# A change to a kernel

A Trainium2 kernel in raw Bass. Each change is traced through the code before it is run; then its result is given, and at the end why.

## The inputs

The reference program's inputs, by name, type and shape:

~~~text
L0_attn_x: float32 [8, 2048, 512]
L0_attn_log_A: float32 [512, 64]
L0_attn_B_param: float32 [512, 64]
L0_attn_C: float32 [512, 64]
L0_attn_D: float32 [512]
L0_ffn_ln_g: float32 [512]
L0_ffn_ln_b: float32 [512]
L0_ffn_w_qkv_l: float32 [512, 1536]
L0_ffn_w_out_l: float32 [512, 512]
L0_ffn_null_q: float32 [512]
L0_ffn_rt_q: float32 [1, 512]
L0_ffn_rt_kv: float32 [1, 512]
L0_ffn_rms_g: float32 [512]
L0_ffn_w_q_h: float32 [512, 512]
L0_ffn_w_kv_h: float32 [512, 8, 128]
L0_ffn_null_kv: float32 [2, 8, 64]
L0_ffn_w_out_h: float32 [512, 512]
~~~

## The kernel

This version passes the check below. Parts that the changes do not touch are left out, as marked.

~~~python
from contextlib import ExitStack
import numpy as np
import concourse.bass as bass
import concourse.mybir as mybir
F32 = mybir.dt.float32
I32 = mybir.dt.int32
U32 = mybir.dt.uint32
BF16 = mybir.dt.bfloat16
F32R = mybir.dt.float32r
ALU = mybir.AluOpType
ACT = mybir.ActivationFunctionType
AX_X = mybir.AxisListType.X
P = 128
BATCH, SEQ, DIM, STATE = 8, 2048, 512, 64
HEADS, DH = 8, 64
HDH = HEADS * DH
QKV = 3 * HDH
WIN = 64
PAIRS = HEADS // 2
CHUNK = P
NCH = SEQ // CHUNK
TILES = BATCH * NCH
# ... lines 23 to 26 left out
NQ, NKV = 512, 1024
K_EFF_Q, K_EFF_KV = 576.0, 1152.0
CPAIRS = DIM // 2
SUB = 16
SPAIRS = SUB // 2
NSUB = DIM // SUB
SUBS_PER_GROUP = P // SUB
KPAD = 2 * CHUNK - 1
def open_tensors(nc, ctx, dtype=F32):
    def sb(name, shape, dt=dtype):
        return ctx.enter_context(nc.sbuf_tensor(name, shape, dt))
    def ps(name, shape, dt=dtype):
        return ctx.enter_context(nc.psum_tensor(name, shape, dt))
    def sem(name):
        return ctx.enter_context(nc.semaphore(name))
    return sb, ps, sem
def spread(ap, *dims):
    return bass.AP(tensor=ap.tensor, offset=ap.offset, ap=[list(ap.ap[0])] + [list(d) for d in dims])
def wait(eng, sem, value):
    if not isinstance(value, int) or value > 0:
        eng.wait_ge(sem, value)
# ... lines 48 to 57 left out
def prepare_phase(nc, x, log_A, B_param, C, D, keep, kpad, first_group, first_in, new_sem, spent):
# ... lines 59 to 61 left out
    with ExitStack() as ctx:
        sb, ps, _ = open_tensors(nc, ctx)
        def sem(name):
            spent["prepare"].append(new_sem(name))
            return spent["prepare"][-1]
# ... lines 67 to 93 left out
        taps_made = sem("taps_made")
        taps_kept = sem("taps_kept")
# ... lines 96 to 101 left out
        ident, steps = keep["ident"], keep["steps"]
        with nc.Block() as block:
# ... lines 104 to 120 left out
            def _(pool):
                nc.gpsimd.memset(ident[:, :], 0.0).then_inc(ident_made, 1)
                pool.wait_ge(ident_made, 1)
                nc.gpsimd.affine_select(out=ident[:, :], in_=ident[:, :], compare_op=ALU.not_equal, fill=1.0,
                                        base=0, pattern=[[-1, P]], channel_multiplier=1).then_inc(ident_made, 1)
                nc.gpsimd.iota(steps[:, :], pattern=[[1, CHUNK + 1]], base=0, channel_multiplier=0,
                               allow_small_or_imprecise_dtypes=True).then_inc(iota_made, 1)
# ... lines 128 to 130 left out
            def _(pe):
                pe.wait_ge(par_in, 64)
                pe.wait_ge(ident_made, 2)
                for n in range(3):
                    for h in range(2):
                        last = nc.tensor.transpose(ps_t[:, n, h, :], raw[:, n, h, :], ident[:, :])
                last.then_inc(par_turned, 1)
                pe.wait_ge(cb_made, 1)
# ... lines 139 to 145 stand in the diff
                                                    start=True, stop=True)
                        last.then_inc(taps_made, 1)
                each(pe, NSUB // 2, taps_of_two)
                pe.wait_ge(taps_kept, NSUB)
# ... lines 150 to 153 left out
            def _(act):
# ... lines 155 to 157 left out
                nc.scalar.activation(abar[:, :], ea[:, :], ACT.Exp, scale=-DT).then_inc(rates, 1)
                act.wait_ge(dve, 3)
# ... lines 160 to 166 stand in the diff
                                scale=keep["log_abar"][:, columns((s2 * 2 + par) * SPAIRS + q, 1)])
                        last.then_inc(powers_made, 1)
# ... lines 169 to 210 left out
    def step(ins):
        nonlocal n
        n += 1
        ins.then_inc(chain, 1)
        v.wait_ge(chain, n)
# ... lines 216 to 218 left out
    step(nc.vector.scalar_tensor_tensor(out=tmp[:, :], in0=tmp[:, :], scalar=0.25, in1=tmp[:, :],
                                        op0=ALU.mult, op1=ALU.mult))
    step(nc.vector.tensor_tensor(tmp2[:, :], bn[:, :, 2], bn[:, :, 5], ALU.add))
    step(nc.vector.scalar_tensor_tensor(out=tmp[:, :], in0=tmp2[:, :], scalar=1.0 / (2 * half), in1=tmp[:, :],
                                        op0=ALU.mult, op1=ALU.add))
# ... lines 224 to 230 left out
def conv_phase(nc, x, keep, kpad, x2, first_group, first_in, new_sem, spent):
    COLS = NCH * BATCH
# ... lines 233 to 235 left out
    with ExitStack() as ctx:
        sb, ps, _ = open_tensors(nc, ctx)
        def sem(name):
            spent["convolution"].append(new_sem(name))
            return spent["convolution"][-1]
# ... lines 241 to 272 left out
        with nc.Block() as block:
# ... lines 274 to 299 left out
            def _(v):
                HALF = SUB // 2
# ... lines 302 to 321 left out
                def step(g, sub, it, par, g_next, sub_next, ahead=True):
                    if ahead:
                        scan(it + 1, 1 - par)
                    for h in range(2):
                        v.wait_ge(y_made, it * 4 + 2 * h + 2)
                        if g_next is not None:
                            normalise(g_next, sub_next, it + 2, par, h)
                        for f in BANKS[2 * h:2 * h + 2]:
                            add_y(g, sub, f)
# ... lines 331 to 434 left out
                        last = nc.tensor.matmul(ps_tail[:, q, :], powers_back[:, q, :], keep["ident"][:, :],
                                                start=True, stop=True)
# ... lines 437 to 482 left out
        sb, ps, sem = open_tensors(nc, ctx)
# ... lines 484 to 494 left out
        cols_in, raw_in, rest_in, made, hi_made, dve = (sem(f"lw_{n}") for n in "cols_in raw_in rest_in made hi dve".split())
# ... lines 496 to 499 left out
        parts = ((slice(0, HDH), g_q), (slice(HDH, QKV), g_col))
# ... lines 501 to 553 left out
                nc.vector.tensor_reduce(rt_mean[:, :], w["rt"][:, :, :], AX_X, ALU.add).then_inc(dve, 1)
# ... lines 555 to 558 left out
                    last = nc.vector.tensor_scalar(w["rt"][:, r], w["rt"][:, r], rt_mean[:, r:r + 1], None, ALU.subtract)
                last.then_inc(dve, 1)
                v.wait_ge(made, ROW)
                nc.vector.tensor_tensor(w["row"][:, :], ps_row[:, :], null_row[:, :], ALU.add).then_inc(dve, 1)
# ... lines 563 to 575 left out
ROUTES = 2
ROWS = ROUTES * BATCH
QB, KVB = NQ // P, NKV // P
RING = 8
GT = 4
FIRST = 8
LOOK = 5
STAT_AT = ((0, 1), (2,), (3, 4), (5,))
SLOTS = 6
# ... lines 585 to 587 left out
def product(nc, out, left, right, first=True, last=True):
    (lh, ll), (rh, rl) = left, right
# ... lines 590 to 603 stand in the diff
        square_all = sb("l_square", [P, 3, FIRST])
        root_all = sb("l_root", [P, 3, FIRST])
        newton_all = sb("l_newton", [P, 3, FIRST])
        xn = sb("l_xn", [P, DIM])
        dot_out = sb("l_dot_out", [P, DIM])
        dots = sb("l_dots", [P, ROUTES, PER_SEQ])
# ... lines 610 to 617 stand in the diff
        s_t = dot_out[:, ROUTES * P:2 * ROUTES * P].rearrange("p (r t) -> p r t", r=ROUTES)
# ... lines 619 to 622 left out
        val = sb("l_val", [P, RING, HDH])
# ... lines 624 to 626 left out
        total = sb("l_total", [P, 2, 2, PAIRS])
# ... lines 628 to 635 left out
        ps_a = ps("l_ps_a", [P, 512])
        ps_b = ps("l_ps_b", [P, 512])
        ps_c = ps("l_ps_c", [P, 512])
        ps_d = ps("l_ps_d", [P, 512])
        sum_all = ps_d[:, 0:ROUTES], ps_a[:, 0:ROUTES]
# ... lines 641 to 651 stand in the diff
        res_out = [sem(f"l_res_out{i}") for i in range(2)]
# ... lines 653 to 662 left out
        ident = keep["ident"]
        LO, HI = slice(0, WIN), slice(WIN, P)
# ... lines 665 to 676 left out
        def units(j):
# ... lines 678 to 686 left out
        def done(n):
            return min(n, TILES) if isinstance(n, int) else n
        def steps(eng, body, between=None, looped=LOOK):
            def always(k):
                return True
            for g in range(NCH):
                body(g, g, lambda k, g=g: g - k >= 0, 0)
            with eng.Fori(1, looped) as b:
                for j in range(NCH):
                    body(b * NCH + j, j, always, b)
            for g in range(looped * NCH, LOOK * NCH):
                body(g, g % NCH, always, g // NCH)
            if between is not None:
                between()
            with eng.Fori(LOOK, BATCH - 1) as b:
                for j in range(NCH):
                    body(b * NCH + j, j, always, b, True)
            for g in range(TILES - NCH, TILES + 11):
                body(g, g % NCH, lambda k, g=g: 0 <= g - k < TILES, g // NCH, True)
# ... lines 706 to 725 left out
        with nc.Block() as block:
# ... lines 727 to 766 left out
            def _(pe):
# ... lines 768 to 836 left out
                def between():
# ... lines 838 to 848 left out
                    pe.wait_ge(r_handed, MAX_KEPT)
                    pe.wait_ge(blocks_made, BLOCKS)
                def sum_over_blocks(to, kind, n):
                    ready, made = (counted, count_made) if kind == "bit" else (exp_made_r, total_made)
                    wait(pe, ready, n + 1)
                    nc.tensor.matmul(to, blocks[:, :], sums, start=True, stop=True).then_inc(made, 1)
                def sum_taken(kind, n):
                    if kind == "bit":
# ... lines 857 to 864 stand in the diff
                    if live(10):
                        wait(pe, o_kept, g - 9)
                        wait(pe, xt_kept, done(g + 1))
                        if not live(0):
                            wait(pe, side_kept, done(g - 8))
# ... lines 870 to 872 left out
                        last.then_inc(out_made, 1)
# ... lines 874 to 881 stand in the diff
                        if live(7):
                            scores_ready(g, j)
                        unit(ps_a, units(j)[1], u2_made)
# ... lines 885 to 899 left out
                    if live(8):
# ... lines 901 to 906 left out
                        wait(pe, u2_kept, done(g - 2))
                        turn_main(ps_a, t, 1, main1_made)
                    if live(3):
                        wait(pe, o_kept, g - 8)
# ... lines 911 to 913 left out
                        transpose_x(g + 1, j + 1)
# ... lines 915 to 920 stand in the diff
                if kind == "v":
                    return val[:, (group * GT + n) % RING, :]
# ... lines 923 to 1014 left out
            def _(v):
# ... lines 1016 to 1033 left out
                    def step(ins):
                        nonlocal done
                        done += 1
                        ins.then_inc(stat_step, 1)
                        v.wait_ge(stat_step, at + done)
# ... lines 1039 to 1068 left out
                    nc.vector.scalar_tensor_tensor(out=keep["rms_scale"][:, one], in0=root[:, 2, :],
                                                   scalar=float(np.float32(DIM ** 0.5)), in1=root[:, 0, :],
                                                   op0=ALU.mult, op1=ALU.mult)
# ... lines 1072 to 1080 left out
                        nc.vector.tensor_tensor_reduce(dot_out[:, :], x_tile, w["rt"][:, r], 1.0, 0.0,
                                                       ALU.mult, ALU.add, to[r]).then_inc(dot_step, 1)
# ... lines 1083 to 1096 left out
                def step(ins, at=None):
                    nonlocal r_steps
                    r_steps += 1
                    ins.then_inc(r_step, 1)
                    v.wait_ge(r_step, r_steps if at is None else at + r_steps)
# ... lines 1102 to 1132 left out
                def between():
# ... lines 1134 to 1138 left out
                    nc.vector.tensor_tensor(s_all, s_all, spread(keep["rstd2"][:, :], [0, ROUTES], [1, TILES]),
                                            ALU.mult).then_inc(r_handed, 1)
                    v.wait_ge(r_turned, S_TURNED)
                    step(nc.vector.tensor_copy(s_t, ps_a[:, 0:ROUTES * P].rearrange("p (r t) -> p r t", r=ROUTES)))
                    nc.vector.tensor_reduce(part_max, s_t, AX_X, ALU.max).then_inc(r_handed, 1)
                    v.wait_ge(r_turned, MAX_TURNED)
                    step(nc.vector.tensor_reduce(row_max[:, :], ps_a[0:ROUTES, 2 * P:3 * P].rearrange("r (b t) -> r b t", t=NCH),
                                                 AX_X, ALU.max))
                    nc.vector.tensor_copy(row_wide[:, :].rearrange("r (b t) -> r b t", t=NCH),
# ... lines 1148 to 1158 stand in the diff
                        new_gap(at)
                    elif kind == "last":
                        new_a(n)
                        last_gap()
                    elif kind == "scores":
                        nc.vector.memset(cut[:, :], 0)
                        step(nc.vector.memset(bit, 1 << BIG_BIT))
                        v.wait_ge(scores_made, 1)
# ... lines 1167 to 1180 left out
                def keep_side(j):
                    for rows, at, cut in ((LO, slice(WIN, P), j == NCH - 1), (HI, slice(0, WIN), j == 0)):
                        to = pt_side[rows, :, :, at]
# ... lines 1184 to 1188 left out
                def body(g, j, live, b, routing=False):
# ... lines 1190 to 1239 left out
                    if not routing:
# ... lines 1241 to 1243 left out
                        if j % GT == 0 and not (isinstance(g, int) and g == 0):
                            squares(b * PER_SEQ + (j // GT * SLOTS + FIRST - SLOTS), SLOTS, bn[:, (j // GT - 1) % 2],
# ... lines 1246 to 1251 stand in the diff
                by_seq = blocks[:, :].rearrange("p (b t) -> p b t", t=NCH)
                nc.gpsimd.memset(blocks[:, :], 1.0).then_inc(blocks_made, 1)
                pool.wait_ge(blocks_made, 1)
                nc.gpsimd.affine_select(out=by_seq, in_=by_seq, compare_op=ALU.is_ge, fill=0.0, base=0,
                                        pattern=[[-NCH, BATCH], [0, NCH]], channel_multiplier=1).then_inc(blocks_made, 1)
                pool.wait_ge(blocks_made, 2)
                nc.gpsimd.affine_select(out=by_seq, in_=by_seq, compare_op=ALU.is_ge, fill=0.0, base=NCH - 1,
                                        pattern=[[NCH, BATCH], [0, NCH]], channel_multiplier=-1).then_inc(blocks_made, 1)
                pool.wait_ge(zeroed, ZEROED)
                def body(g, j, live, b, routing=False):
                    if live(9):
                        at = (j - 9) % 2
                        wait(pool, xres_in[at], (g - j) * 8 + 16 * ((j - 9) // 2 + 1))
                        if isinstance(g, int) and g < NCH:
                            wait(pool, dot_step, late_dots_before(j - 1) + 2)
                        elif not routing and j == 0:
                            wait(pool, dot_step, b * (2 * PER_SEQ) + 2 * FIRST)
                        nc.gpsimd.tensor_tensor(xres[:, at, :], xres[:, at, :], w["row"][:, :], ALU.add).then_inc(x_plus, 1)
                    if live(7):
                        t = (j - 7) % NCH
                        wait(pool, inv_made, g - 6)
                        for h in range(2):
# ... lines 1274 to 1280 stand in the diff
    raw_kv = sb("hw_raw_kv", [P, KC, HEADS, 2, DH])
    raw_parts = sb("hw_raw_parts", [P, 2, KC, HDH])
# ... lines 1283 to 1297 left out
        for row, src in ((w["null_v"][:, :], null_kv[1]), (w["null_row"][:, :], null_q)):
            sp.dma_start(row, bass.AP(tensor=src.tensor, offset=src.offset,
                                      ap=[[0, P], [1, DIM]])).then_inc(loaded, 16)
    def on_gpsimd(pool):
# ... lines 1302 to 1315 left out
        nc.gpsimd.tensor_tensor(w["null_k"][DH:P, :, 0], raw_null[DH:P, :], null_hi[DH:P, :].bitcast(F32),
                                ALU.subtract).then_inc(lo_made, 1)
        pool.wait_ge(lo_made, 4)
    def on_scalar(act):
# ... lines 1320 to 1322 left out
        act.wait_ge(scaled, 3 * KC + 1)
        nc.scalar.activation(w["q_hi"][:, :, :], raw_q[:, :, :], ACT.Identity).then_inc(hi_made, 1)
# ... lines 1325 to 1374 stand in the diff
            def _(sp):
# ... lines 1376 to 1413 stand in the diff
                        pe.wait_ge(what_moved, r2 * 2 + par + 1)
                        wait(pe, list_kept, r2 * 2)
# ... lines 1416 to 1418 left out
                        last.then_inc(list_made, 1)
                each(pe, ROWS // 2, lists_of_two)
# ... lines 1421 to 1427 stand in the diff
                        wait(act, list_made, r2 * 2)
                        nc.scalar.activation(row_what[par][:, :, :, :],
                                             what[:, columns(row * NCH, NCH), :, :], ACT.Identity).then_inc(what_moved, 1)
                    for par in range(2):
                        row = r2 * 2 + par
                        act.wait_ge(list_made, row + 1)
                        nc.scalar.activation(listed[:, columns(row, 1), :, :].rearrange("p o w h -> p (o w h)"),
                                             ps_list[par][:, 0:PARTS * HI], ACT.Identity).then_inc(list_kept, 1)
                each(act, ROWS // 2, lists_of_two)
            @block.vector
            def _(v):
                done = 0
                def step(ins):
                    nonlocal done
# ... lines 1442 to 1509 stand in the diff
                        nc.vector.tensor_tensor(one_hot[par][:, :, :],
                                                spread(column[:, columns((r2 * 2 + par) * NCH, NCH)], [1, NCH], [0, P]),
# ... lines 1512 to 1517 stand in the diff
                                             total_no[:, :, :].rearrange("p (r b) h -> p r b h", r=ROUTES),
                                             spread(first_token[:, :], [0, ROUTES], [1, BATCH], [0, HI]), ALU.add))
                for n, name in enumerate(("factor", "mean", "scale")):
                    step(nc.vector.tensor_tensor(lists[name][:, :, :], listed[:, :, 2 + 3 * n, :], listed[:, :, 3 + 3 * n, :],
                                                 ALU.add))
                    step(nc.vector.tensor_tensor(lists[name][:, :, :], lists[name][:, :, :], listed[:, :, 4 + 3 * n, :],
# ... lines 1524 to 1530 stand in the diff
    ROWT = GT * GROUPS
    KVG = GROUPS - 1
    KT = NKV // P
    SLOTS = 4
    STEPS = QB * HEADS
    LAST = BATCH * QB - 1
    HALF = KT // 2
    with ExitStack() as ctx:
        sb, ps, sem = open_tensors(nc, ctx)
# ... lines 1540 to 1545 left out
        xt_hi = [sb("h_xt_hi0", rows_shape, F32R), nc.alloc_sbuf_tensor_at("h_xt_hi1", rows_shape, F32R, offset=at_prob)]
        xt_lo = [sb("h_xt_lo0", rows_shape, F32R), nc.alloc_sbuf_tensor_at("h_xt_lo1", rows_shape, F32R, offset=at_probs_t)]
# ... lines 1548 to 1554 stand in the diff
        null_gap = sb("h_null_gap", [P, 2, HEADS])
# ... lines 1556 to 1576 left out
        ident = keep["ident"]
# ... lines 1578 to 1960 left out
def ssm_then_routed_attention(nc, x, log_A, B_param, C, D, ln_g, ln_b, w_qkv, w_out, null_q, rt_q, rt_kv,
                              rms_g, w_q_h, w_kv_h, null_kv, w_out_h, out):
    kpad = nc.dram_tensor("taps_padded", (DIM, KPAD), F32, kind="Internal").ap()
    x2 = nc.dram_tensor("x2", (BATCH, SEQ, DIM), F32, kind="Internal").ap()
    with ExitStack() as whole:
        sb, _, _ = open_tensors(nc, whole)
        keep = {"ident": sb("ident", [P, P]), "steps": sb("steps", [P, P + 1])}
        with ExitStack() as convolution:
# ... lines 1969 to 1974 left out
            prepare_phase(nc, x, log_A, B_param, C, D, keep, kpad, first_group, first_in, new_sem, spent)
            conv_phase(nc, x, keep, kpad, x2, first_group, first_in, new_sem, spent)
        sb, _, _ = open_tensors(nc, whole)
# ... lines 1978 to 2001 stand in the diff
_OUT = (BATCH, SEQ, DIM)
# ... lines 2003 to 2016 left out
~~~

## The check

Each version is built for the chip and then run in the instruction-level simulator with its race detector on. The run must end, and the outputs must be finite and agree with the reference within bounds. A version can fail by a data race, a semaphore race, a deadlock, NaN or inf, wrong values, a read of memory that it has not written, or a refusal by the build. The simulator fills memory that was never written with NaN and refuses most reads of bytes that still belong to an earlier tile. The race detector takes semaphore waits and drains, with what follows from them, as order. Queue order serves between TensorE's matmuls and transposes, except in the row-tile case below; on another engine it does not order a compute instruction's write after an earlier compute instruction's read, whatever the distance. It also counts as data races, when nothing orders them, two engines on one PSUM bank and 32-partition quadrant, reads included; two matmuls from different row tiles of one tiling mode into one bank and quadrant; and two Pool instructions in which different Q7 cores both read or both write the same 16 partitions, the cores being counted from each operand's start partition. A wait on an engine's compute instruction covers its earlier compute instructions. Most reads of SBUF or PSUM bytes last written under another tensor's name are refused, padding included.

## Change 1, to the kernel above

~~~diff
--- before.py
+++ after.py
@@ -139,7 +139,7 @@
                 def taps_of_two(s2):
                     for par in range(2):
                         pe.wait_ge(powers_made, s2 * 2 + par + 1)
-                        wait(pe, taps_kept, s2 * 2 + par)
+                        wait(pe, taps_kept, s2 * 2 + par - 1)
                         for q in range(SPAIRS):
                             last = nc.tensor.matmul(ps_taps[par][:, 2 * q:2 * q + 2], powers[par][:, q, :],
                                                     cb_two[:, columns((s2 * 2 + par) * SPAIRS + q, 1), :],
@@ -160,7 +160,7 @@
                 act.wait_ge(iota_made, 1)
                 def powers_of_two(s2):
                     for par in range(2):
-                        wait(act, taps_made, s2 * 2)
+                        wait(act, taps_made, s2 * 2 + par - 1)
                         for q in range(SPAIRS):
                             last = nc.scalar.activation(
                                 powers[par][:, q, :], steps[:, 0:CHUNK], ACT.Exp,
@@ -590,14 +590,25 @@
     nc.tensor.matmul(out, lh, rh, start=first, stop=False)
     nc.tensor.matmul(out, lh, rl, start=False, stop=False)
     return nc.tensor.matmul(out, ll, rh, start=False, stop=last)
-def light_phase(nc, x2, out, w, keep, s_all, cut):
+COLS = ROWS * NCH
+PARTS = 2 + 3 * 3
+def place_tables(ahead, rt, s_all):
+    units = [ahead[:, n // 2, n % 2 * COLS:(n % 2 + 1) * COLS] for n in range(2 * SLOTS)]
+    t = dict(zip(("over_c", "equal_c", "count", "offset", "place", "chosen", "place_i", "block_i", "rest",
+                  "token_row", "token_tile"), units))
+    t["place_i"], t["block_i"] = t["place_i"].bitcast(I32), t["block_i"].bitcast(I32)
+    t["ones"], t["before"] = units[11][:, 0:P], units[11][:, P:2 * P]
+    t["column"], t["block_no"], t["score_c"] = rt[:, 0, 0:COLS], rt[:, 0, COLS:2 * COLS], s_all.rearrange("p r t -> p (r t)")
+    t["parts"] = ahead[:, 0:3, :].rearrange("p s n -> p (s n)").bitcast(BF16)[:, 0:COLS * PARTS].rearrange(
+        "p (c m) -> p c m", m=PARTS)
+    return t
+def light_phase(nc, x2, out, w, keep, s_all, cut, ahead, tables):
     assert FIRST + LOOK * PER_SEQ == TILES and FIRST <= 2 * SLOTS
     x2_t = x2.rearrange("b (c p) d -> (b c) p d", p=P)
     out_t = out.rearrange("b (c p) d -> (b c) p d", p=P)
     with ExitStack() as ctx:
         sb, ps, sem = open_tensors(nc, ctx)
         xin = sb("l_xin", [P, 2, DIM])
-        ahead = sb("l_ahead", [P, SLOTS, DIM])
         xres = sb("l_xres", [P, 2, DIM])
         bn = sb("l_bn", [P, 2, SLOTS, 6])
         dev_var = sb("l_dev_var", [P, 2, FIRST])
@@ -610,8 +621,9 @@
         blocks = sb("l_blocks", [P, P])
         row_wide = sb("l_row_wide", [ROUTES, P])
         row_max = sb("l_row_max", [ROUTES, BATCH])
-        small = sb("l_small", [P, 6, ROUTES])
-        part_max, s_max, neg_a, top, sums, log_sum = (small[:, n] for n in range(6))
+        small = sb("l_small", [P, 7, ROUTES])
+        part_max, s_max, neg_a, top, sums, log_sum, take = (small[:, n] for n in range(7))
+        room = sb("l_room", [P, ROWS])
         whole = sb("l_whole", [P, 3, ROUTES], U32)
         bit, cand, gain = (whole[:, n] for n in range(3))
         gap = dot_out[:, 0:ROUTES * P].rearrange("p (r t) -> p r t", r=ROUTES)
@@ -641,11 +653,12 @@
         x_in = [sem(f"l_x_in{i}") for i in range(2)]
         ahead_in = [sem(f"l_ahead_in{i}") for i in range(SLOTS)]
         first_in = sem("l_first_in")
-        (blocks_made, r_handed, r_turned, gap_made, exp_made_r, total_made, log_made, scores_made, counted, count_made, r_step) = (
+        (blocks_made, tables_made, r_handed, r_turned, gap_made, exp_made_r, total_made, log_made, scores_made, counted, count_made, r_step) = (
             sem("l_r_" + n) for n in
-            "blocks handed turned gap exp total log scores counted count step".split())
-        S_SCALED, MAX_MADE, MAX_WIDE, MAX_KEPT = range(1, 5)
-        S_TURNED, MAX_TURNED, MAX_SPREAD = range(1, 4)
+            "blocks tables handed turned gap exp total log scores counted count step".split())
+        S_SCALED, MAX_MADE, MAX_WIDE, MAX_KEPT, MASKS_MADE, MASKS_KEPT, CHOSEN_MADE, PLACES_KEPT = range(1, 9)
+        S_TURNED, MAX_TURNED, MAX_SPREAD, MASKS_TURNED, TIES_COUNTED, PLACES_COUNTED = range(1, 7)
+        TABLES = 5
         BLOCKS = 3
         LOG_K = [float(np.float32(np.log(np.float32(k)))) for k in (K_EFF_Q, K_EFF_KV)]
         xres_in = [sem(f"l_xres_in{i}") for i in range(2)]
@@ -857,8 +870,34 @@
                         wait(pe, r_step, bit_kept(n))
                     else:
                         wait(pe, log_made, n + 1)
+                def free_banks(g):
+                    wait(pe, u3_kept, done(g - 2))
+                    wait(pe, o_kept, g - 8)
+                    wait(pe, main1_kept, g - 7)
+                def turn_masks(g):
+                    pe.wait_ge(r_handed, MASKS_MADE)
+                    free_banks(g)
+                    for to, src in ((ps_d[:, 0:COLS], gap), (ps_d[:, COLS:2 * COLS], s_t), (ps_a[:, 0:COLS], s_all)):
+                        for r in range(ROUTES):
+                            last = nc.tensor.transpose(to[:, r * P:(r + 1) * P], src[:, r, :], ident[:, :])
+                    last.then_inc(r_turned, 1)
+                def count_ties(g):
+                    pe.wait_ge(r_handed, MASKS_KEPT)
+                    pe.wait_ge(tables_made, TABLES)
+                    free_banks(g)
+                    nc.tensor.matmul(ps_d[:, 0:COLS], tables["before"], tables["equal_c"], start=True, stop=True)
+                    nc.tensor.matmul(ps_d[:, COLS:2 * COLS], tables["ones"], tables["equal_c"], start=True, stop=True)
+                    nc.tensor.matmul(ps_a[:, 0:COLS], tables["ones"], tables["over_c"], start=True,
+                                     stop=True).then_inc(r_turned, 1)
+                def count_places(g):
+                    pe.wait_ge(r_handed, CHOSEN_MADE)
+                    free_banks(g)
+                    nc.tensor.matmul(ps_d[:, 0:COLS], tables["before"], tables["chosen"], start=True, stop=True)
+                    nc.tensor.matmul(ps_d[:, COLS:2 * COLS], tables["ones"], tables["chosen"], start=True,
+                                     stop=True).then_inc(r_turned, 1)
                 def body(g, j, live, b, routing=False):
                     tasks = [t for t in rounds(g, j, b) if t[0] != "scores"] if routing else []
+                    late = g - TILES if isinstance(g, int) else -1
                     if live(4):
                         wait(pe, main0_kept, g - 8)
                         first_unit(g, j)
@@ -874,8 +913,10 @@
                     if tasks:
                         wait(pe, u3_kept, done(g - 3))
                         sum_over_blocks(sum_all[0], *tasks[0])
-                    elif routing and live(3):
+                    elif late == 0:
                         sum_taken("bit", BIG_BIT - 1)
+                    elif late in (2, 3, 4):
+                        pe.wait_ge(r_handed, (MASKS_KEPT, CHOSEN_MADE, PLACES_KEPT)[late - 2])
                     if live(3):
                         wait(pe, main1_kept, g - 8)
                         wait(pe, xt_kept, done(g + 1))
@@ -915,6 +956,12 @@
                     if len(tasks) > 1:
                         wait(pe, main1_kept, g - 7)
                         sum_over_blocks(sum_all[1], *tasks[1])
+                    if late == 1:
+                        turn_masks(g)
+                    if late == 2:
+                        count_ties(g)
+                    if late == 3:
+                        count_places(g)
                 steps(pe, body, between)
             def unit_target(what):
                 kind, n, group = what
@@ -1148,11 +1195,94 @@
                                           spread(row_max[:, :], [1, BATCH], [0, NCH])).then_inc(r_handed, 1)
                     v.wait_ge(r_turned, MAX_SPREAD)
                     nc.vector.tensor_copy(s_max, ps_a[:, 3 * P:3 * P + ROUTES]).then_inc(r_handed, 1)
+                    for r, k in enumerate((NQ, NKV)):
+                        nc.vector.memset(take[:, r:r + 1], float(k))
                     for r in range(ROUTES):
                         last = nc.vector.memset(neg_a[:, r:r + 1],
                                                 float(np.float32(np.log(np.float32(SEQ))) - np.float32(LOG_K[r])))
                     step(last)
                     new_gap()
+                def make_masks():
+                    for r in range(ROUTES):
+                        nc.vector.tensor_scalar(s_t[:, r, :], s_all[:, r, :], cut[:, r:r + 1].bitcast(F32), None, ALU.is_equal)
+                        last = nc.vector.tensor_scalar(gap[:, r, :], s_all[:, r, :], cut[:, r:r + 1].bitcast(F32), None,
+                                                       ALU.is_gt)
+                    last.then_inc(r_handed, 1)
+                def keep_masks():
+                    v.wait_ge(r_turned, MASKS_TURNED)
+                    nc.vector.tensor_copy(tables["over_c"], ps_d[:, 0:COLS])
+                    nc.vector.tensor_copy(tables["equal_c"], ps_d[:, COLS:2 * COLS])
+                    nc.vector.tensor_copy(tables["score_c"], ps_a[:, 0:COLS]).then_inc(r_handed, 1)
+                def by_row(a):
+                    return a.rearrange("p (r t) -> p r t", t=NCH)
+                def add_tiles_before():
+                    place, count, offset = (tables[n] for n in ("place", "count", "offset"))
+                    counts, offsets = by_row(count), by_row(offset)
+                    step(nc.vector.memset(offsets[:, :, 0:1], 0.0))
+                    for t in range(1, NCH):
+                        step(nc.vector.tensor_tensor(offsets[:, :, t], offsets[:, :, t - 1], counts[:, :, t - 1], ALU.add))
+                    step(nc.vector.tensor_tensor(place, place, offset, ALU.add))
+                def choose():
+                    place, chosen, over_c, equal_c = (tables[n] for n in ("place", "chosen", "over_c", "equal_c"))
+                    v.wait_ge(r_turned, TIES_COUNTED)
+                    nc.vector.tensor_copy(place, ps_d[:, 0:COLS])
+                    nc.vector.tensor_copy(tables["count"], ps_d[:, COLS:2 * COLS])
+                    step(nc.vector.tensor_reduce(room[:, :], by_row(ps_a[:, 0:COLS]), AX_X, ALU.add))
+                    step(nc.vector.tensor_tensor(room[:, :].rearrange("p (r b) -> p r b", b=BATCH),
+                                                 spread(take, [1, ROUTES], [0, BATCH]),
+                                                 room[:, :].rearrange("p (r b) -> p r b", b=BATCH), ALU.subtract))
+                    add_tiles_before()
+                    step(nc.vector.tensor_tensor(by_row(chosen), by_row(place), spread(room[:, :], [1, ROWS], [0, NCH]),
+                                                 ALU.is_lt))
+                    step(nc.vector.tensor_tensor(chosen, chosen, equal_c, ALU.mult))
+                    nc.vector.tensor_tensor(chosen, chosen, over_c, ALU.add).then_inc(r_handed, 1)
+                def keep_places():
+                    v.wait_ge(r_turned, PLACES_COUNTED)
+                    nc.vector.tensor_copy(tables["place"], ps_d[:, 0:COLS])
+                    nc.vector.tensor_copy(tables["count"], ps_d[:, COLS:2 * COLS]).then_inc(r_handed, 1)
+                    v.wait_ge(r_handed, PLACES_KEPT)
+                    add_tiles_before()
+                def make_columns():
+                    place_i, block_i, column = (tables[n] for n in ("place_i", "block_i", "column"))
+                    step(nc.vector.tensor_copy(place_i, tables["place"]))
+                    step(nc.vector.tensor_scalar(block_i, place_i, P.bit_length() - 1, None, ALU.logical_shift_right))
+                    step(nc.vector.tensor_scalar(place_i, place_i, P - 1, None, ALU.bitwise_and))
+                    step(nc.vector.tensor_copy(tables["block_no"], block_i))
+                    step(nc.vector.tensor_copy(column, place_i))
+                    step(nc.vector.scalar_tensor_tensor(out=column, in0=column, scalar=1.0, in1=tables["chosen"],
+                                                        op0=ALU.add, op1=ALU.mult))
+                    step(nc.vector.tensor_scalar(column, column, -1.0, None, ALU.add))
+                def token_parts():
+                    v.wait_ge(tables_made, TABLES)
+                    step(nc.vector.tensor_copy(tables["parts"][:, :, 0], tables["token_row"]))
+                    step(nc.vector.tensor_copy(tables["parts"][:, :, 1], tables["token_tile"]))
+                def value_parts(n):
+                    def by_route(a):
+                        return a.rearrange("p (r c) -> p r c", r=ROUTES)
+                    rest, parts = tables["rest"], tables["parts"]
+                    value = tables["score_c"] if n == 0 else spread(keep[("mean2", "rms_scale")[n - 1]][:, :],
+                                                                    [0, ROUTES], [1, TILES])
+                    left = rest if n == 0 else by_route(rest)
+                    for m in range(3):
+                        part = parts[:, :, 2 + 3 * n + m]
+                        part = part if n == 0 else by_route(part)
+                        step(nc.vector.tensor_copy(part, value if m == 0 else left))
+                        if m < 2:
+                            step(nc.vector.tensor_tensor(left, value if m == 0 else left, part, ALU.subtract))
+                def late_routing(n):
+                    if n == 0:
+                        make_masks()
+                    elif n == 1:
+                        keep_masks()
+                    elif n == 2:
+                        choose()
+                    elif n == 3:
+                        keep_places()
+                    elif n == 4:
+                        make_columns()
+                        token_parts()
+                    elif n < 8:
+                        value_parts(n - 5)
                 def do_task(kind, n, at):
                     if kind == "round":
                         new_a(n, at)
@@ -1246,6 +1376,8 @@
                                     b * (STAT_STEPS * NCH // GT) + j // GT * STAT_STEPS)
                     if len(tasks) > 1:
                         do_task(*tasks[1], at)
+                    if isinstance(g, int) and g >= TILES:
+                        late_routing(g - TILES)
                 steps(v, body, between)
             @block.gpsimd
             def _(pool):
@@ -1274,7 +1406,18 @@
                             mine = prob[t % 2][:, h, :, :]
                             nc.gpsimd.tensor_tensor(mine, mine, spread(inv[:, t % 2, h, :], [1, PAIRS], [0, WIN + P]),
                                                     ALU.mult).then_inc(p_normed, 1)
-                steps(pool, body)
+                def make_tables():
+                    pool.wait_ge(dot_step, 2 * TILES)
+                    for a, pattern, mult in ((tables["token_row"], [[0, COLS]], 1),
+                                             (tables["token_tile"], [[0, ROWS], [1, NCH]], 0)):
+                        nc.gpsimd.iota(a, pattern=pattern, base=0, channel_multiplier=mult,
+                                       allow_small_or_imprecise_dtypes=True).then_inc(tables_made, 1)
+                    nc.gpsimd.memset(tables["ones"], 1.0).then_inc(tables_made, 1)
+                    nc.gpsimd.memset(tables["before"], 1.0).then_inc(tables_made, 1)
+                    pool.wait_ge(tables_made, 4)
+                    nc.gpsimd.affine_select(out=tables["before"], in_=tables["before"], compare_op=ALU.is_ge, fill=0.0, base=-1,
+                                            pattern=[[1, P]], channel_multiplier=-1).then_inc(tables_made, 1)
+                steps(pool, body, make_tables)
 def heavy_weights(nc, ctx, rms_g, w_q, w_kv, null_kv, w_out, null_q, w):
     sb, _, sem = open_tensors(nc, ctx)
     raw_q = sb("hw_raw_q", [P, KC, HDH])
@@ -1325,50 +1468,22 @@
         nc.scalar.activation(w["k_hi"][:, :, :], raw_parts[:, 0], ACT.Identity).then_inc(hi_made, 1)
         nc.scalar.activation(w["v_hi"][:, :, :], raw_parts[:, 1], ACT.Identity).then_inc(hi_made, 1)
     return on_sync, on_gpsimd, on_scalar
-def routing_phase(nc, score, cut, keep, lists, weights):
-    COLS = ROWS * NCH
+def routing_phase(nc, tables, keep, lists, weights):
     HI = max(QB, KVB)
-    PARTS = 2 + 3 * 3
     with ExitStack() as ctx:
         sb, ps, sem = open_tensors(nc, ctx)
-        ones = sb("r_ones", [P, P])
-        before = sb("r_before", [P, P])
-        take = sb("r_take", [P, ROUTES])
-        over = sb("r_over", [P, ROUTES, P])
-        equal = sb("r_equal", [P, ROUTES, P])
-        over_c = sb("r_over_c", [P, ROUTES, BATCH, NCH])
-        equal_c = sb("r_equal_c", [P, ROUTES, BATCH, NCH])
-        score_c = sb("r_score_c", [P, COLS])
-        count = sb("r_count", [P, ROWS, NCH])
-        offset = sb("r_offset", [P, ROWS, NCH])
-        place = sb("r_place", [P, COLS])
-        place_i = sb("r_place_i", [P, COLS], I32)
-        block_i = sb("r_block_i", [P, COLS], I32)
-        room = sb("r_room", [P, ROWS])
-        chosen = sb("r_chosen", [P, COLS])
-        column = sb("r_column", [P, COLS])
-        block_no = sb("r_block_no", [P, COLS])
-        token_row = sb("r_token_row", [P, COLS])
-        token_tile = sb("r_token_tile", [P, COLS])
         first_token = sb("r_first_token", [P, BATCH])
         total_no = sb("r_total_no", [P, ROWS, HI])
         in_block = sb("r_in_block", [P, COLS, HI], BF16)
-        rest = sb("r_rest", [P, COLS])
-        parts = sb("r_parts", [P, COLS, PARTS], BF16)
         what = sb("r_what", [P, COLS, PARTS, HI], BF16)
         row_what = [sb(f"r_row_what{i}", [P, NCH, PARTS, HI], BF16) for i in range(2)]
         one_hot = [sb(f"r_one_hot{i}", [P, NCH, P], BF16) for i in range(2)]
         listed = sb("r_listed", [P, ROWS, PARTS, HI])
-        ps_turn = ps("r_ps_turn", [P, 4, P])
-        ps_back = ps("r_ps_back", [P, 3, ROUTES, P])
-        ps_before = ps("r_ps_before", [P, 512])
         ps_list = [ps(f"r_ps_list{i}", [P, 512]) for i in range(2)]
-        MASKS_TURNED, TIES_COUNTED, PLACES_COUNTED = range(1, 4)
-        MASKS_MADE, TIES_IN, CHOSEN_IN, WHAT_MADE = range(1, 5)
-        (made, turned, handed, dve, what_moved, hot_made, list_made, list_kept) = (
-            sem("r_" + n) for n in "made turned handed dve what_moved hot_made list_made list_kept".split())
-        ident, steps = keep["ident"], keep["steps"]
-        MADE = 8
+        made, what_made, dve, what_moved, hot_made, list_made, list_kept = (
+            sem("r_" + n) for n in "made what_made dve what_moved hot_made list_made list_kept".split())
+        steps = keep["steps"]
+        column, block_no, parts = tables["column"], tables["block_no"], tables["parts"]
         load_weights, combine_weights, round_weights = heavy_weights(nc, ctx, *weights)
         with nc.Block() as block:
             @block.sync
@@ -1376,38 +1491,11 @@
                 load_weights(sp)
             @block.gpsimd
             def _(pool):
-                nc.gpsimd.memset(ones[:, :], 1.0).then_inc(made, 1)
-                nc.gpsimd.memset(before[:, :], 1.0).then_inc(made, 1)
-                for a, pattern, mult in ((token_row, [[0, COLS]], 1), (token_tile, [[0, ROWS], [1, NCH]], 0),
-                                         (first_token, [[SEQ, BATCH]], 0)):
-                    nc.gpsimd.iota(a[:, :], pattern=pattern, base=0, channel_multiplier=mult,
-                                   allow_small_or_imprecise_dtypes=True).then_inc(made, 1)
-                for r, k in enumerate((NQ, NKV)):
-                    nc.gpsimd.memset(take[:, r:r + 1], float(k)).then_inc(made, 1)
-                pool.wait_ge(made, MADE - 1)
-                nc.gpsimd.affine_select(out=before[:, :], in_=before[:, :], compare_op=ALU.is_ge, fill=0.0, base=-1,
-                                        pattern=[[1, P]], channel_multiplier=-1).then_inc(made, 1)
+                nc.gpsimd.iota(first_token[:, :], pattern=[[SEQ, BATCH]], base=0, channel_multiplier=0,
+                               allow_small_or_imprecise_dtypes=True).then_inc(made, 1)
                 combine_weights(pool)
             @block.tensor
             def _(pe):
-                pe.wait_ge(made, MADE)
-                pe.wait_ge(handed, MASKS_MADE)
-                for n, src in enumerate((over, equal, score)):
-                    for r in range(ROUTES):
-                        last = nc.tensor.transpose(ps_back[:, n, r, :], src[:, r, :], ident[:, :])
-                last.then_inc(turned, 1)
-                pe.wait_ge(handed, TIES_IN)
-                nc.tensor.matmul(ps_before[:, 0:COLS], before[:, :], equal_c[:, :, :, :].rearrange("p r b t -> p (r b t)"),
-                                 start=True, stop=True)
-                nc.tensor.matmul(ps_turn[:, 0:2, :].rearrange("p a t -> p (a t)"), ones[:, :],
-                                 equal_c[:, :, :, :].rearrange("p r b t -> p (r b t)"), start=True, stop=True)
-                nc.tensor.matmul(ps_turn[:, 2:4, :].rearrange("p a t -> p (a t)"), ones[:, :],
-                                 over_c[:, :, :, :].rearrange("p r b t -> p (r b t)"), start=True,
-                                 stop=True).then_inc(turned, 1)
-                pe.wait_ge(handed, CHOSEN_IN)
-                nc.tensor.matmul(ps_before[:, 0:COLS], before[:, :], chosen[:, :], start=True, stop=True)
-                nc.tensor.matmul(ps_turn[:, 0:2, :].rearrange("p a t -> p (a t)"), ones[:, :], chosen[:, :],
-                                 start=True, stop=True).then_inc(turned, 1)
                 def lists_of_two(r2):
                     for par in range(2):
                         pe.wait_ge(hot_made, r2 * 2 + par + 1)
@@ -1421,7 +1509,7 @@
             @block.scalar
             def _(act):
                 round_weights(act)
-                act.wait_ge(handed, WHAT_MADE)
+                act.wait_ge(what_made, 1)
                 def lists_of_two(r2):
                     for par in range(2):
                         row = r2 * 2 + par
@@ -1442,68 +1530,12 @@
                     done += 1
                     ins.then_inc(dve, 1)
                     v.wait_ge(dve, done)
-                v.wait_ge(made, MADE)
-                for r in range(ROUTES):
-                    nc.vector.tensor_scalar(equal[:, r, :], score[:, r, :], cut[:, r:r + 1].bitcast(F32), None, ALU.is_equal)
-                    last = nc.vector.tensor_scalar(over[:, r, :], score[:, r, :], cut[:, r:r + 1].bitcast(F32), None,
-                                                   ALU.is_gt)
-                last.then_inc(handed, 1)
-                v.wait_ge(turned, MASKS_TURNED)
-                nc.vector.tensor_copy(over_c[:, :, :, :].rearrange("p r b t -> p r (b t)"), ps_back[:, 0])
-                nc.vector.tensor_copy(equal_c[:, :, :, :].rearrange("p r b t -> p r (b t)"), ps_back[:, 1]).then_inc(handed, 1)
-                step(nc.vector.tensor_copy(score_c[:, :].rearrange("p (r c) -> p r c", r=ROUTES), ps_back[:, 2]))
-                def tiles_before():
-                    step(nc.vector.tensor_copy(count[:, :, :].rearrange("p r t -> p (r t)"),
-                                               ps_turn[:, 0:2, :].rearrange("p a t -> p (a t)")))
-                    step(nc.vector.memset(offset[:, :, 0:1], 0.0))
-                    for t in range(1, NCH):
-                        step(nc.vector.tensor_tensor(offset[:, :, t], offset[:, :, t - 1], count[:, :, t - 1], ALU.add))
-                    step(nc.vector.tensor_tensor(place[:, :], ps_before[:, 0:COLS],
-                                                 offset[:, :, :].rearrange("p r t -> p (r t)"), ALU.add))
-                v.wait_ge(turned, TIES_COUNTED)
-                step(nc.vector.tensor_reduce(room[:, :], ps_turn[:, 2:4, :].rearrange("p a (b t) -> p (a b) t", t=NCH), AX_X,
-                                             ALU.add))
-                step(nc.vector.tensor_tensor(room[:, :].rearrange("p (r b) -> p r b", b=BATCH),
-                                             spread(take[:, :], [1, ROUTES], [0, BATCH]),
-                                             room[:, :].rearrange("p (r b) -> p r b", b=BATCH), ALU.subtract))
-                tiles_before()
-                step(nc.vector.tensor_tensor(chosen[:, :].rearrange("p (r t) -> p r t", t=NCH),
-                                             place[:, :].rearrange("p (r t) -> p r t", t=NCH),
-                                             spread(room[:, :], [1, ROWS], [0, NCH]), ALU.is_lt))
-                step(nc.vector.tensor_tensor(chosen[:, :], chosen[:, :],
-                                             equal_c[:, :, :, :].rearrange("p r b t -> p (r b t)"), ALU.mult))
-                step(nc.vector.tensor_tensor(chosen[:, :], chosen[:, :],
-                                             over_c[:, :, :, :].rearrange("p r b t -> p (r b t)"), ALU.add))
-                nc.vector.memset(offset[:, :, 0:1], 0.0).then_inc(handed, 1)
-                v.wait_ge(turned, PLACES_COUNTED)
-                tiles_before()
-                step(nc.vector.tensor_copy(place_i[:, :], place[:, :]))
-                step(nc.vector.tensor_scalar(block_i[:, :], place_i[:, :], P.bit_length() - 1, None, ALU.logical_shift_right))
-                step(nc.vector.tensor_scalar(place_i[:, :], place_i[:, :], P - 1, None, ALU.bitwise_and))
-                step(nc.vector.tensor_copy(block_no[:, :], block_i[:, :]))
-                step(nc.vector.tensor_copy(column[:, :], place_i[:, :]))
-                step(nc.vector.scalar_tensor_tensor(out=column[:, :], in0=column[:, :], scalar=1.0, in1=chosen[:, :],
-                                                    op0=ALU.add, op1=ALU.mult))
-                step(nc.vector.tensor_scalar(column[:, :], column[:, :], -1.0, None, ALU.add))
-                step(nc.vector.tensor_tensor(in_block[:, :, :], spread(block_no[:, :], [1, COLS], [0, HI]),
+                step(nc.vector.tensor_tensor(in_block[:, :, :], spread(block_no, [1, COLS], [0, HI]),
                                              spread(steps[:, 0:HI], [0, COLS], [1, HI]), ALU.is_equal))
-                step(nc.vector.tensor_copy(parts[:, :, 0], token_row[:, :]))
-                step(nc.vector.tensor_copy(parts[:, :, 1], token_tile[:, :]))
-                def by_route(a):
-                    return a.rearrange("p (r c) -> p r c", r=ROUTES)
-                values = (score_c[:, :], *(spread(keep[n][:, :], [0, ROUTES], [1, TILES]) for n in ("mean2", "rms_scale")))
-                for n, value in enumerate(values):
-                    left = rest[:, :] if n == 0 else by_route(rest[:, :])
-                    for m in range(3):
-                        part = parts[:, :, 2 + 3 * n + m]
-                        part = part if n == 0 else by_route(part)
-                        step(nc.vector.tensor_copy(part, value if m == 0 else left))
-                        if m < 2:
-                            step(nc.vector.tensor_tensor(left, value if m == 0 else left, part, ALU.subtract))
                 for m in range(PARTS):
-                    step(nc.vector.tensor_tensor(what[:, :, m, :], in_block[:, :, :],
-                                                 spread(parts[:, :, m:m + 1], [PARTS, COLS], [0, HI]), ALU.mult))
-                nc.vector.memset(offset[:, :, 0:1], 0.0).then_inc(handed, 1)
+                    last = nc.vector.tensor_tensor(what[:, :, m, :], in_block[:, :, :],
+                                                   spread(parts[:, :, m:m + 1], [PARTS, COLS], [0, HI]), ALU.mult)
+                last.then_inc(what_made, 1)
                 def hot_of_two(r2):
                     for par in range(2):
                         wait(v, list_made, r2 * 2 + par - 1)
@@ -1512,6 +1544,7 @@
                                                 spread(steps[:, 0:P], [0, NCH], [1, P]), ALU.is_equal).then_inc(hot_made, 1)
                 each(v, ROWS // 2, hot_of_two)
                 v.wait_ge(list_kept, ROWS)
+                v.wait_ge(made, 1)
                 step(nc.vector.scalar_tensor_tensor(out=total_no[:, :, :], in0=listed[:, :, 1, :], scalar=float(P),
                                                     in1=listed[:, :, 0, :], op0=ALU.mult, op1=ALU.add))
                 step(nc.vector.tensor_tensor(lists["token"][:, :, :].rearrange("p (r b) h -> p r b h", r=ROUTES),
@@ -1524,7 +1557,7 @@
                                                  ALU.add))
                 step(nc.vector.tensor_scalar(total_no[:, :, :], lists["factor"][:, :, :], -1.0, 1.0, ALU.mult, ALU.add))
                 step(nc.vector.tensor_tensor(lists["factor"][:, :, :], total_no[:, :, :], lists["factor"][:, :, :], ALU.add))
-def heavy_phase(nc, x2, out, w, keep, lists, shared):
+def heavy_phase(nc, x2, out, w, keep, lists, shared, val):
     out_rows = out.rearrange("b n d -> (b n) d")
     x2_rows = x2.rearrange("b n d -> (b n) d")
     GROUPS = 1 + NKV // (GT * P)
@@ -1548,7 +1581,6 @@
         q2_hi = sb("h_q2_hi", [P, HEADS, NQ], F32R)
         q2_lo = sb("h_q2_lo", [P, HEADS, NQ], F32R)
         k2 = sb("h_k2", [P, HEADS, NKV], F32R)
-        val = sb("h_val", [P, KT, HDH])
         neg_null = sb("h_neg_null", [P, QB, HEADS])
         neg_max = sb("h_neg_max", [P, 2, HEADS])
         total = sb("h_total", [P, 2, HEADS])
@@ -1978,24 +2010,27 @@
         lists = {n: sb(f"list_{n}", [P, ROWS, max(QB, KVB)], I32 if n == "token" else F32)
                  for n in ("token", "factor", "mean", "scale")}
         cut = sb("cut", [P, ROUTES], U32)
+        carry = sb("ahead_then_values", [P, SLOTS + ROUTES, DIM])
+        ahead, rt = carry[:, 0:SLOTS, :], carry[:, SLOTS:SLOTS + ROUTES, :]
         shared = sb("scores_then_results", [P, DIM])
         s_all = shared[:, 0:ROUTES * TILES].rearrange("p (r t) -> p r t", r=ROUTES)
         keep["mean2"], keep["rms_scale"] = shared[:, 2 * TILES:3 * TILES], shared[:, 3 * TILES:4 * TILES]
+        place = place_tables(ahead, rt, s_all)
         with ExitStack() as light:
             sb, _, _ = open_tensors(nc, light)
             keep |= {n: sb(n, [P, TILES]) for n in ("rstd2", "shift2", "rstd23", "shift23")}
-            w = {"rt": sb("w_rt", [P, ROUTES, DIM]), "row": sb("w_row", [P, DIM])}
+            w = {"rt": rt, "row": sb("w_row", [P, DIM])}
             w |= {n: sb(f"w_{n}", [P, PAIRS]) for n in ("bias_q", "bias_k")}
             w |= {n: sb(f"w_{n}", [P, KC, QKV], F32R) for n in ("qkv_hi", "qkv_lo")}
             w |= {n: sb(f"w_{n}", [P, KC, DIM], F32R) for n in ("out_hi", "out_lo")}
             light_weights_phase(nc, ln_g, ln_b, w_qkv, w_out, null_q, rt_q, rt_kv, w, spent)
-            light_phase(nc, x2, out, w, keep, s_all, cut)
+            light_phase(nc, x2, out, w, keep, s_all, cut, ahead, place)
         sb, _, _ = open_tensors(nc, whole)
         w = {n: sb(f"w_{n}", [P, KC, HDH], F32R) for n in ("q_hi", "q_lo", "k_hi", "k_lo", "v_hi", "v_lo")}
         w |= {"out": sb("w_out_h", [P, KC, DIM]), "null_k": sb("w_null_k", [P, HEADS, 2], F32R)}
         w |= {n: sb(f"w_{n}", [P, DIM]) for n in ("null_v", "null_row")}
-        routing_phase(nc, s_all, cut, keep, lists, (rms_g, w_q_h, w_kv_h, null_kv, w_out_h, null_q, w))
-        heavy_phase(nc, x2, out, w, keep, lists, shared)
+        routing_phase(nc, place, keep, lists, (rms_g, w_q_h, w_kv_h, null_kv, w_out_h, null_q, w))
+        heavy_phase(nc, x2, out, w, keep, lists, shared, carry)
 _INS = ["L0_attn_x", "L0_attn_log_A", "L0_attn_B_param", "L0_attn_C", "L0_attn_D", "L0_ffn_ln_g", "L0_ffn_ln_b",
         "L0_ffn_w_qkv_l", "L0_ffn_w_out_l", "L0_ffn_null_q", "L0_ffn_rt_q", "L0_ffn_rt_kv", "L0_ffn_rms_g",
         "L0_ffn_w_q_h", "L0_ffn_w_kv_h", "L0_ffn_null_kv", "L0_ffn_w_out_h"]
~~~

### Trace

**Step 1. The hunks in order.**
- Prepare, PE: `taps_kept` wait drops from `s2*2+par` to `s2*2+par-1`; touches `ps_taps[par]`.
- Prepare, ACT: `taps_made` wait becomes `s2*2+par-1`; touches `powers[par]`.
- New `place_tables`: views of `ahead`, `rt` and `s_all`. `l_ahead` goes.
- `l_small` grows to 7 rows, `room` is new; new semaphore `tables_made`; `r_handed` runs to 8, `r_turned` to 6.
- PE: `free_banks`, three late jobs on `ps_d` and `ps_a`, the `late` waits.
- Vector: `take` memsets, eight `late_routing` parts. Pool: `make_tables`.
- `routing_phase` loses that work; `heavy_phase` takes `carry` as `val`; allocations move.

**Step 2. Are the looser waits in prepare one short?** Sub-block number k = 2·s2+par uses buffer k mod 2, last used by k-2. PE may overwrite `ps_taps[par]` once k-1 evacuations are counted: k=2 waits 1, k=3 waits 2, k=31 waits 30. ACT overwrites `powers[par]` after k-1 tap groups, each counted on the group's last matmul. Trip 0 gives -1 and 0, which `wait` skips if `s2` is an integer there; `hot_of_two` uses the same form. The counts are exact.

PE now writes one `ps_taps` buffer while the other may be being read. The skill's PSUM page makes two engines on one bank and quadrant a collision. The shapes lie in lines 67 to 93, left out, so whether the two share a bank is not printed.

**Step 3. Do the views fit and stay apart?** `COLS` = 16·16 = 256; twelve units of 256 fp32 fill six slots of 512. `parts` needs 256·11 = 2816 bf16 = 5632 bytes of the 6144 in slots 0 to 2, so it covers units 0 to 4 and part of unit 5 (`chosen`). `make_columns` has its last read of `chosen` in a `step`, and `token_parts` comes after. `place_i`, `block_i`, `rest`, the token tables and unit 11 begin at byte 6144 or later. `column` and `block_no` lie in `rt`, `score_c` in `s_all`. The overlay is consistent.

`spread(parts[:, :, m:m+1], ...)` rebuilds an AP from `ap.tensor`. The dtype belongs to the tensor handle, so the bf16 view holds if `bitcast` returns such a handle.

**Step 4. Who still uses `ahead` and `rt` when they are overwritten?** Pool waits `dot_step` 2·`TILES` = 256. The dots total 2·8 + 5·48 = 256, so the value is reached exactly by the end of the look-ahead. This runs as `between`, after Pool's bodies 0 to 79; vector body 79 needs no later Pool body in the printed lines, so no cycle appears. Vector's own writes come much later, after stepped self-waits that cover its earlier dots. Whether a statistics read of `ahead` follows the last dot is in left-out lines; the printed dot is what increments the counter.

Pool's two iotas and two memsets give 4, `affine_select` waits 4 and gives 5 = `TABLES`. All operands start at partition 0, so the Q7 cores do not cross.

**Step 5. Do `r_handed` and `r_turned` close the chain?** After `between`, `r_handed` is 4 and `r_turned` 3. Late 0 (g=128): vector `make_masks`, 5. Late 1: PE waits 5, transposes, `r_turned` 4; vector copies, `r_handed` 6. Late 2: PE waits 6 mid-body and `TABLES`, counts ties, 5; vector `choose`, 7. Late 3: PE waits 7, counts, 6; vector `keep_places`, 8. Late 4: PE waits 8. Late parts 4 to 7 are vector only, and bodies run to late 10. Each number has one producer, and PE's body g needs vector's end of body g-1, so there is no circular wait in this chain.

**Step 6. Can `free_banks` block?** At g=129 it wants `u3_kept` 127, `o_kept` 121 and `main1_kept` 122. In the older code, body g waits `u3_kept` g-3 before its own third unit, so that body brings the count to g-2. At g=131 `done` caps it at 128. `main1_kept` g-7 is what the second task already waits for in the same place, and `o_kept` g-8 is an existing mid-body wait. Vector's `late_routing` is last in its body. If vector keeps the third unit only in the next body, this would lock; those lines are left out, though nothing printed suggests that lag.

**Step 7. Is either bank overwritten before vector has read it?** In body 130 the new wait for `MASKS_KEPT` stands before the `live(3)` block that writes `ps_a` through `unit(ps_a, ...)`, and before the later main turn. It is outside `live(3)`, so it still acts at g=131 and 132. The `live(10)` product precedes it, but its printed waits are `xt_kept` and `side_kept`, those of another bank. Old task sums into `ps_d` took the same place.

The old `elif routing and live(3)` became `late == 0`. Could a body before 128 have no task? Then PE would overwrite an unread sum. The old branch waited for the last bit in any empty body, so empty bodies occur only after all tasks are issued. That the list fills through body 127 depends on left-out `rounds`; this stays unproven.

**Step 8. Vector hazards.** `make_masks` reuses `gap` and `s_t`; the ACT reads of `gap` precede `scores_made`, which vector has waited for. `keep_masks` overwrites `s_all` after `MASKS_TURNED`, hence after the PE transposes and vector's own compare. In `choose`, the unstepped copies to `place` and `count` are covered by the stepped reduction. `take` is covered by `step(last)`. `keep_places` waits for its own increment 8 before `add_tiles_before`. The arithmetic matches the removed code: place plus tile offsets, below `room`, times equal, plus over.

Each vector instruction has at most one PSUM input, and Pool touches only SBUF.

**Step 9. Routing, heavy, space.** `what_made` sits on the last of 11 products; `first_token` has its own `made` wait. `carry` is [P, 8, 512], equal to the old `val` with `KT` = 8, and keeps one name throughout. Light gains about 72 bytes; routing loses about 23 KiB against 16 KiB held.

**Step 10. Weighing.** No printed line breaks. The riskiest new access is the late use of `ps_d` and `ps_a` among the tail units, closed by `free_banks` before and `pe.wait_ge(r_handed, ...)` after. The residual doubts are the `ps_taps` banks and bodies without tasks before 128, both races if real. The forecast is a pass.

Verdict before the run: it passes the check (chance of passing: 75 in 100).

### Result

The version passed the check. It also gave the right result on a Trainium2 chip.

## Why change 1 passed

A near version failed with a data race:

~~~text
PsumBankConflict: PSUM bank conflict (core 0): PE WRITE(l_ps_d) and the earlier DVE READ(l_ps_d) both use PSUM bank 7, partitions 0-31, and nothing orders them: the earlier instruction is DVE instruction #3453 and engine PE is only synchronized with DVE instructions through #3451.
Prior Instruction I-20849 : DVE TensorTensor wait:S[l_o_hi_kept]>=123 out=[dt.float32r@l_at_lo_set:[[512, 128], [1, 512]]] in=[dt.float32@l_ps_d_set:[[512, 128], [1, 512]], dt.float32@l_at_hi_set:[[512, 128], [1, 512]]] op=AluOpType.subtract  update:S[l_o_kept]++1
[cut]
~~~

From that version to this one:

~~~diff
--- before.py
+++ after.py
@@ -873,4 +873,5 @@
                 def free_banks(g):
                     wait(pe, u3_kept, done(g - 2))
+                    wait(pe, o_kept, g - 8)
                     wait(pe, main1_kept, g - 7)
                 def turn_masks(g):
~~~

The easiest place to break was the late reuse of `l_ps_d` while the vector engine still reads an attention output there. Three `o_kept` waits could cover that read in body g: `wait(pe, o_kept, g - 9)` under `live(10)`, `wait(pe, o_kept, g - 8)` under `live(3)`, and the same wait in `free_banks`.

At g=129 and 130, `live(3)` holds, so 121 and 122 are awaited before the late job. At g=131, g-3 is 128 and `live(3)` ends; `live(10)` gives only 122. `count_places` then writes `ps_d[:, 0:COLS]`, so `free_banks(131)` must supply 123.

The near version differs only by lacking that line. Its message names a DVE subtract reading `l_ps_d`, with `S[l_o_hi_kept]>=123` and an increment of `o_kept`, against a PE write with no order between them. The PE instruction is not named; count 123 makes it likely the write in `count_places`.

The rule, two engines on one bank and quadrant without order, is in the message and on the Trainium skill's PSUM page, which makes it a hardware error. The chip run of this version gave the right result; the near version on a chip: not run.

The trace in hindsight. The forecast was right. Step 10 decided it, naming the late use of `ps_d` and crediting `free_banks` as a whole. Step 6 tested `o_kept` only for blocking, and no step asked what orders the output read at g=131, where the `live(3)` wait no longer runs.

Step 7 is false: "its printed waits are `xt_kept` and `side_kept`". Three are printed; the first is `wait(pe, o_kept, g - 9)`, 122 at g=131, one short of the 123 needed.

Steps 2 (banks of `ps_taps`), 4 (later reads of `ahead`), 6 (when the third unit is kept), 7 (bodies without tasks) and 8 (earlier readers of `gap`) rested on left-out lines. The pass settles these for the simulator, and step 3's doubt about the `bitcast` view.

To carry over. When jobs are added to a pipeline's drain and reuse its PSUM banks, evaluate each guarding wait at that trip number. A `live(k)` wait that protected the bank in earlier bodies may no longer run, and another wait may be one count short.
